# A change to a kernel

A Trainium2 kernel in raw Bass. Each change is traced through the code before it is run; then its result is given, and at the end why.

## The inputs

From the reference program:

~~~python
kernel_name = 'mk_pixart_resid_d1_seqx_r4_3ef942'
~~~

The reference program's inputs, by name, type and shape:

~~~text
x: float32 [8, 512, 256]
ctx_1024: float32 [8, 64, 256]
condB_tau: float32 [8]
fside_BxS2_0: float32 [8, 64]
L0_xcond_Wq: float32 [256, 256]
L0_xcond_bq: float32 [256]
L0_xcond_Wk: float32 [256, 256]
L0_xcond_bk: float32 [256]
L0_xcond_Wv: float32 [256, 256]
L0_xcond_bv: float32 [256]
L0_xcond_Wo: float32 [256, 256]
L0_xcond_bo: float32 [256]
L0_ffn_ln1_w: float32 [256]
L0_ffn_ln2_w: float32 [256]
L0_ffn_Wq: float32 [256, 256]
L0_ffn_bq: float32 [256]
L0_ffn_Wk: float32 [256, 64]
L0_ffn_bk: float32 [64]
L0_ffn_Wv: float32 [256, 64]
L0_ffn_bv: float32 [64]
L0_ffn_qn_w: float32 [16]
L0_ffn_kn_w: float32 [16]
L0_ffn_Wg: float32 [16, 16]
L0_ffn_bg: float32 [16]
L0_ffn_Wo: float32 [256, 256]
L0_ffn_bo: float32 [256]
L0_ffn_Wr: float32 [256, 8]
L0_ffn_br: float32 [8]
L0_ffn_W1: float32 [8, 256, 1024]
L0_ffn_b1: float32 [8, 1024]
L0_ffn_W2: float32 [8, 512, 256]
L0_ffn_b2: float32 [8, 256]
~~~

## The kernel

This version passes the check below. Parts that the changes do not touch are left out, as marked.

~~~python
from contextlib import ExitStack
import numpy as np
import concourse.bass as bass
from concourse import mybir
F32 = mybir.dt.float32
F32R = mybir.dt.float32r
BF16 = mybir.dt.bfloat16
I32 = mybir.dt.int32
U32 = mybir.dt.uint32
ALU = mybir.AluOpType
ACT = mybir.ActivationFunctionType
X = mybir.AxisListType.X
P = 128
B, L, D = 8, 512, 256
S = 64
H, E = 16, 16
KV = 4
HS = H + KV
QKV = (H + 2 * KV) * E
NE, HID = 8, 512
C = D // P
T = L // P
TT = B * T
N = B * L
NT = TT + NE - 1
PAIRS = H // 2
# ... lines 27 to 37 left out
CONST, CONST_N = columns([
    ("ident", P), ("causal", P), ("before", P), ("ones", P), ("same_head", P), ("row", P),
# ... lines 40 to 42 left out
PAR, PAR_N = columns([
    ("c_bo", D), ("bqkv", QKV), ("f_bo", D), ("ln2", D), ("qkn", KV * E), ("qn", KV * E), ("br", NE), ("c_bv", D),
    ("tau", B), ("c_bq", C), ("c_bk", C), ("bg", 1), ("ln1", C), ("Wg", P),
])
WGT, WGT_N = columns([("c_q", D), ("c_o", D), ("qkv", QKV), ("f_o", D), ("r", NE)])
CTX, CTX_N = columns([("c_k", D), ("c_v", D), ("ctx", B * S)])
class Steps:
    def __init__(self, sem, names):
        self.sem, self.names = sem, list(names)
        self.n = len(self.names)
        self.index = {name: i for i, name in enumerate(self.names)}
        assert len(self.index) == self.n
    def value(self, b, name):
        return b * self.n + (self.index[name] + 1)
def wait(eng, steps, b, name):
    v = steps.value(b, name)
    if isinstance(v, int) and v <= 0:
        return
    eng.wait_ge(steps.sem, v)
POINTS = 3 * PAIRS
AT = {"cs0": 0, "cs1": 1, "cT0": 2, "cs2": 3, "co0": 3, "cT1": 4, "cs3": 5, "co1": 5,
      "cT2": 6, "co2": 7, "cT3": 7, "co3": 8, "wo": 10, "ln2": 11, "y": 11, "h": 12, "hT": 13, "qkv0": 14, "qkv1": 15,
      "rope": 16, "norm": 17, "split": 18, "twice": 19, "st0": 21, "st1": 23}
# ... lines 66 to 71 stand in the diff
TILES4 = range(T)
ST0, ST1 = ["stk0", "stq0", "stq1", "stq2", "stq3"], ["stk1", "stq4", "stq5", "stq6", "stq7"]
ST_ACT = ST0[0::2] + ST1[1::2]
NEWTON = [f"{op}{k}" for k in range(3) for op in ("newton_a", "newton_b", "newton_c")]
FRONT_PE = in_order(AT, [(f"co{t}", [f"co{t}"]) for t in TILES4]
                    + [(f"cT{t}", [f"cT{t}0", f"cT{t}1"]) for t in TILES4]
                    + [(f"cs{t}", [f"cs{t}0", f"cs{t}1"]) for t in TILES4]
                    + [("wo", ["wo0", "wo1"]), ("hT", ["hT0", "hT1"]), ("qkv0", ["qkv0", "qkv1"]), ("qkv1", ["qkv2", "qkv3"]),
# ... lines 80 to 91 left out
HEAD_PE, HEAD_ACT = ["xT0", "xT1", "cq0", "cq1"], ["xT0", "xT1"]
HEAD_DVE = ["ln1_stats", "ln1_aggr", "xn", "cq0", "cq1"]
HEAD_POOL = ["ln1_eps", "ln1_rstd", "kbd", "vbd", "xbo"]
# ... lines 95 to 115 left out
SCORE_BANKS = 2
SCORE_BANK = {name: i % SCORE_BANKS for i, name in enumerate(UNITS)}
def before_in_ring(units, bank, name):
    same = [n for n in units if bank[n] == bank[name]]
# ... lines 120 to 128 left out
def build(nc, ins, out):
    with ExitStack() as ctx:
        def sb(name, shape, dt=F32):
            return ctx.enter_context(nc.sbuf_tensor(name, shape, dt))
        def sem(name):
            return ctx.enter_context(nc.semaphore(name))
        banks = ctx.enter_context(nc.psum_tensor("banks", [P, 8, L], F32))
        ps_s, ps_v, ps_f, ps_b = banks[:, 0:2], banks[:, 2:4], banks[:, 4:7], banks[:, 7]
        ps_up = banks[:, 0:4].rearrange("p (d half) n -> p d (half n)", d=2)
        const = sb("const", [P, CONST_N])
# ... lines 139 to 144 left out
        ln_eps, rms_eps = sb("ln_eps", [P, T]), sb("rms_eps", [P, T])
        sq = sb("sq", [P, PAIRS, L], F32R)
        sk = sb("sk", [P, 2, L], F32R)
        WEX = C * 2 * HID + HID // P * D
# ... lines 149 to 162 left out
        kT = take(C, B * S)
        kbd = take(C, PAIRS, S)
        v_all = take(B, D)
        vbd = take(PAIRS, 2 * E)
        x_in = take(T, D)
        xn = take(T, D)
# ... lines 169 to 172 left out
        cs = take(2, H * S)
# ... lines 174 to 180 left out
        par = take(PAR_N)
        wgt = take(C, WGT_N)
        x1 = take(2, T, D)
        y = take(2, T, D)
        qkv = take(T, QKV)
# ... lines 186 to 190 left out
        h2 = take(T, D)
        h2T = gate
        stats = take(3, T, 6)
        mv = take(3, T, 2)
        tiny = take(12, T)
# ... lines 196 to 202 left out
        assert used[0] <= ARENA, used[0]
        ctxw = arena[:, pt_at:pt_at + C * CTX_N].rearrange("p (c n) -> p c n", c=C)
        delta_r = arena[0:3, stack_at:stack_at + B * S]
        delta_s = arena[0:3, stack_at + B * S:stack_at + 2 * B * S]
        delta_parts = arena[0:3, stack_at + 2 * B * S:stack_at + 4 * B * S].bitcast(BF16).rearrange("p (k n) -> p k n", k=4)
        delta3 = sb("delta3", [3, B * S], BF16)
        ones3 = sb("ones3", [3, P], BF16)
        carrier = sb("carrier", [1, 2])
        def wait_apart(eng, steps, b, name):
            wait(eng, steps, b, name)
            if eng is nc.gpsimd:
# ... lines 214 to 216 left out
        def cst(name, rows=P):
            a, n = CONST[name]
            return const[0:rows, a:a + n]
        def prm(name, rows=P):
            a, n = PAR[name]
            return par[0:rows, a:a + n]
        def w(name):
            a, n = WGT[name]
            return wgt[:, :, a:a + n]
        def cx(name):
            a, n = CTX[name]
            return ctxw[:, :, a:a + n]
# ... lines 229 to 236 stand in the diff
        f_dve, f_pool = Steps(sem("front_dve"), FRONT_DVE), Steps(sem("front_pool"), FRONT_POOL)
        a_pe, a_act = Steps(sem("scores_pe"), UNITS), Steps(sem("probs_act"), UNITS)
        a_pool, v_pe = Steps(sem("masked_pool"), MASKS), Steps(sem("attended_pe"), ATTENDED)
        v_dve, n_dve = Steps(sem("values_dve"), ["v"]), Steps(sem("attention_dve"), ["rec0", "n0", "rec1", "n1"])
        b_pe, b_act = Steps(sem("back_pe"), BACK_PE), Steps(sem("back_act"), BACK_ACT)
# ... lines 242 to 248 stand in the diff
            if n in HEAD_PE:
                front_reader[n] = (h_act, n) if n in HEAD_ACT else (h_dve, n)
            elif n in FRONT_ACT:
                front_reader[n] = (f_act, n)
            elif n[:2] == "cs":
                front_reader[n] = (f_dve, "csub" + n[2:])
            elif n[:2] == "wo":
# ... lines 256 to 285 left out
        b2 = take2(NE, D)
        hot_at = at[0]
        res = take2(4, D)
        got = take2(2, 2 * D)
# ... lines 290 to 293 left out
        yo = take2(2, D)
        small = [take2(TT, NE) for _ in range(9)]
        rsmall = take2(12, TT + NE)
        assert at[0] <= ARENA, at[0]
# ... lines 298 to 305 left out
        g_pe, u_pe, t_pe, y_pe = (Steps(sem(name), ["done"]) for name in ("rows_T_pe", "up_pe", "hidden_T_pe", "down_pe"))
        g_act, sig_act, t_act = (Steps(sem(name), ["done"]) for name in ("rows_T_act", "sigmoid_act", "hidden_T_act"))
        ub_dve, hid_dve = (Steps(sem(name), ["done"]) for name in ("up_bias_dve", "hidden_dve"))
        yb_dve, out_dve = (Steps(sem(name), ["done"]) for name in ("down_bias_dve", "output_dve"))
        in_pool, out_pool = (Steps(sem(name), ["done"]) for name in ("rows_in_pool", "rows_out_pool"))
# ... lines 311 to 313 left out
        def expert_weights(sp, e):
            sp.dma_start(wex[:, e, 0:C * 2 * HID].rearrange("p (c n) -> p c n", c=C),
                         ins["W1"][e].rearrange("(c p) n -> p c n", p=P)).then_inc(w_ready[e], 16)
            sp.dma_start(wex[:, e, C * 2 * HID:WEX].rearrange("p (c n) -> p c n", c=HID // P),
                         ins["W2"][e].rearrange("(c p) n -> p c n", p=P)).then_inc(w_ready[e], 16)
        def early_loads(sp):
            for steps in (f_pe, f_act, f_dve, f_pool, h_pe, h_act, h_dve, h_pool):
                sp.wait_ge(steps.sem, B * steps.n)
            for e in range(EARLY):
                expert_weights(sp, e)
        def moe_loads(sp):
            sp.wait_ge(b_dve.sem, B * b_dve.n)
            sp.wait_ge(rows_stored, 32 * B)
            for e in range(NE):
                if e >= EARLY:
                    expert_weights(sp, e)
                sp.dma_start(b1[:, e, :], ins["b1"][e:e + 1, :].to_broadcast([P, 2 * HID])).then_inc(w_ready[e], 16)
                sp.dma_start(b2[:, e, :], ins["b2"][e:e + 1, :].to_broadcast([P, D])).then_inc(w_ready[e], 16)
        def pe_routing(pe):
            pe.wait_ge(r_dve, R_HOT)
            hot = small[2].rearrange("p t e -> p (t e)")
            nc.tensor.matmul(ps_f[:, 0, 0:TT * NE], cst("before"), hot, start=True, stop=True)
            nc.tensor.matmul(ps_f[:, 1, 0:TT * NE], cst("ones"), hot, start=True, stop=True).then_inc(r_pe, 1)
# ... lines 337 to 343 left out
        def dve_routing(dve):
            count = [0]
            def done(inst):
                count[0] += 1
                inst.then_inc(r_dve, 1)
                dve.wait_ge(r_dve, count[0])
            def over_e(v):
                return v.unsqueeze(2).to_broadcast([P, TT, NE])
            v = nc.vector
            tt = v.tensor_tensor
            wait(dve, b_dve, B - 1, "lg")
            dve.wait_ge(rows_stored, 32 * B)
            mx, rank = rsmall[:, 0, 0:TT], cst("rank")
# ... lines 357 to 359 left out
            done(tt(score, eq, rank.unsqueeze(1).to_broadcast([P, TT, NE]), ALU.mult))
            done(v.tensor_reduce(mx, score, X, ALU.max))
            done(tt(hot, score, over_e(mx), ALU.is_equal))
            assert count[0] == R_HOT
# ... lines 364 to 366 left out
            done(v.tensor_copy(tot, ps_f[:, 1, 0:TT * NE].rearrange("p (t e) -> p e t", e=NE)))
            cur, k = tot, 1
            for nxt in (et[1], et[2], et[1], et[2], et[1]):
                v.tensor_copy(nxt[:, :, 0:k], cur[:, :, 0:k])
                done(tt(nxt[:, :, k:], cur[:, :, k:], cur[:, :, 0:TT - k], ALU.add))
# ... lines 372 to 375 left out
            done(tt(et[3], run[:, :, TT - 1:TT].to_broadcast([P, NE, TT]), cst("tile_limit").unsqueeze(1).to_broadcast([P, NE, TT]), ALU.is_gt))
            tiles, first, first_row = rsmall[:, 1, 0:NE], rsmall[:, 2, 0:NE], rsmall[:, 3, 0:NE]
            done(v.tensor_reduce(tiles, et[3], X, ALU.add))
            square = small[7].rearrange("p t e -> p (t e)")[:, 0:NE * NE].rearrange("p (a b) -> p a b", a=NE)
            done(tt(square, tiles.unsqueeze(1).to_broadcast([P, NE, NE]), cst("earlier").rearrange("p (a b) -> p a b", a=NE), ALU.mult))
            done(v.tensor_reduce(first, square, X, ALU.add))
            done(v.tensor_scalar(first_row, first, float(P), None, ALU.mult))
            base = et[3]
            done(tt(base, before, first_row.unsqueeze(2).to_broadcast([P, NE, TT]), ALU.add))
            row_te = small[8]
            done(tt(row_te, ps_f[:, 0, 0:TT * NE].rearrange("p (t e) -> p t e", e=NE), base.rearrange("p e t -> p t e"), ALU.add))
            done(tt(row_te, row_te, hot, ALU.mult))
            row = rsmall[:, 4, 0:TT]
            done(v.tensor_reduce(row, row_te, X, ALU.add))
# ... lines 390 to 396 left out
            done(tt(tile_hot[:, :, 0, :], cst("tile_no").unsqueeze(1).to_broadcast([P, TT, NT + 1]),
                    tile_f.unsqueeze(2).to_broadcast([P, TT, NT + 1]), ALU.is_equal))
            done(v.tensor_scalar(tile_hot[:, :, 1, :], tile_hot[:, :, 0, :], cst("token")[:, 0:1], None, ALU.mult))
            done(tt(tile_hot[:, :, 2, :], tile_hot[:, :, 0, :], cst("tile_no")[:, 0:TT].unsqueeze(2).to_broadcast([P, TT, NT + 1]), ALU.mult))
            assert count[0] == R_TILE_HOT, count[0]
            for t in range(0, TT, HOT_CHUNK):
                done(tt(row_hot[:, t:t + HOT_CHUNK, :], cst("row").unsqueeze(1).to_broadcast([P, HOT_CHUNK, P]),
                        in_tile_f[:, t:t + HOT_CHUNK].unsqueeze(2).to_broadcast([P, HOT_CHUNK, P]), ALU.is_equal))
# ... lines 405 to 407 left out
            done(tt(cmp, cst("tile_no").unsqueeze(2).to_broadcast([P, nt1, NE]), first.unsqueeze(1).to_broadcast([P, nt1, NE]), ALU.is_ge))
            done(v.tensor_reduce(te, cmp, X, ALU.add))
            done(v.tensor_scalar(tile_expert[:], te, -1.0, None, ALU.add))
            dve.wait_ge(r_pe, 2)
            pad = rsmall[:, 11, 0:nt1]
            done(v.tensor_scalar(pad, ps_v[:, 0, 0:nt1], -float(OUT_OF_RANGE), float(OUT_OF_RANGE), ALU.mult, ALU.add))
            token = rsmall[:, 10, 0:nt1]
            done(v.tensor_scalar(token, ps_v[:, 0, 2 * nt1:3 * nt1], float(P), None, ALU.mult))
            done(tt(routed[:, 0, :], token, ps_v[:, 0, nt1:2 * nt1], ALU.add))
            done(tt(routed[:, 1, :], routed[:, 0, :], pad, ALU.add))
            assert count[0] == R_DONE, count[0]
        def tiles(eng, first, step, last):
# ... lines 420 to 423 left out
            with eng.Fori(2, loops) as k:
# ... lines 425 to 429 left out
        def done(eng, steps, j):
            wait(eng, steps, j, "done")
        def no_tile(j):
            return isinstance(j, int) and not 0 <= j < NT
        def expert(eng, j):
            return eng.value_load(tile_expert[0:1, bass.ds(j, 1)], min_val=0, max_val=NE - 1)
        def dma_done(eng, sems, k, d):
            n = 2 * k + d // 2 + 1
            if not (isinstance(n, int) and n <= 0):
                eng.wait_ge(sems[d % 2], n * 16)
        def rows_there(eng, k, d):
            dma_done(eng, rows_got, k, d)
        def stored(eng, k, d):
            dma_done(eng, out_stored, k, d)
        def y_bank(d):
            return ps_f[:, 2, 0:D] if d % 2 else ps_b[:, 0:D]
        def pe_moe(pe):
            pe.wait_ge(r_dve, R_DONE)
            def rows_T(j, k, d):
# ... lines 449 to 452 left out
                for c in range(C):
                    last = nc.tensor.transpose(ps_f[:, 0, c * P:(c + 1) * P], got[:, d % 2, c * P:(c + 1) * P], ident)
# ... lines 455 to 470 left out
            def hidden_T(j, d):
                done(pe, hid_dve, j)
                done(pe, t_act, j - 1)
                for c in range(HID // P):
                    last = nc.tensor.transpose(ps_f[:, 1, c * P:(c + 1) * P], sg[:, d % 2, c * P:(c + 1) * P], ident)
                last.then_inc(t_pe.sem, 1)
            def down(j, d):
# ... lines 478 to 482 left out
                for c in range(HID // P):
                    a = C * 2 * HID + c * D
                    last = nc.tensor.matmul(y_bank(d), actT[:, d % 2, c * P:(c + 1) * P],
                                            wex[:, bass.ds(e, 1), a:a + D].rearrange("p x n -> p (x n)"),
# ... lines 487 to 498 left out
        def act_moe(act):
            act.wait_ge(r_dve, R_DONE)
            def rows_T(j, d):
# ... lines 502 to 505 left out
                nc.scalar.activation(gT[:, d % 2, :, :].rearrange("p c n -> p (c n)"), ps_f[:, 0, 0:C * P], ACT.Copy).then_inc(g_act.sem, 1)
            def residual(j, k, d):
# ... lines 508 to 511 left out
                nc.scalar.activation(res[:, d % 4, :], got[:, d % 2, D:2 * D], ACT.Copy).then_inc(res_act.sem, 1)
            def hidden_T(j, d):
                done(act, t_pe, j)
                done(act, y_pe, j - 2)
                nc.scalar.activation(actT[:, d % 2, :], ps_f[:, 1, :], ACT.Copy).then_inc(t_act.sem, 1)
# ... lines 517 to 534 left out
        def dve_moe(dve):
            def hidden(j, d):
# ... lines 537 to 542 left out
                nc.vector.tensor_tensor(ub[:, d % 2, :], ps_up[:, d % 2, :], b1[:, bass.ds(e, 1), :].rearrange("p x n -> p (x n)"), ALU.add).then_inc(ub_dve.sem, 1)
                done(dve, sig_act, j)
                nc.vector.tensor_tensor(sg[:, d % 2, :], ub[:, d % 2, 0:HID], sg[:, d % 2, :], ALU.mult).then_inc(hid_dve.sem, 1)
            def output(j, k, d):
# ... lines 547 to 551 left out
                nc.vector.tensor_tensor(yo[:, d % 2, :], y_bank(d), b2[:, bass.ds(e, 1), :].rearrange("p x n -> p (x n)"), ALU.add).then_inc(yb_dve.sem, 1)
                done(dve, res_act, j)
                done(dve, yb_dve, j)
                nc.vector.tensor_tensor(yo[:, d % 2, :], yo[:, d % 2, :], res[:, d % 4, :], ALU.add).then_inc(out_dve.sem, 1)
# ... lines 556 to 593 left out
        def bank_free(eng, unit, b, head=True):
            prev, ago = before_in_bank(unit, head)
            st, name = front_reader[prev]
            wait(eng, st, b - ago, name)
        def fb(unit):
            return ps_f[:, FRONT_BANK[unit], :]
        def pe_transposes(unit, b, blocks, steps):
            for i, blk in enumerate(blocks):
# ... lines 602 to 608 stand in the diff
                                            start=(c == 0), stop=(c == C - 1))
            last.then_inc(su_pe, 1)
# ... lines 611 to 617 stand in the diff
                                                start=(c == 0), stop=(c == C - 1))
                last.then_inc(su_pe, 1)
        def pe_head(pe, p, b):
            if p == HEAD_AT["xT"]:
                wait(pe, h_dve, b, "xn")
                for c in range(C):
                    bank_free(pe, f"xT{c}", b)
                    pe_transposes(f"xT{c}", b, [xn[:, t, c * P:(c + 1) * P] for t in range(T)], h_pe)
            if p == HEAD_AT["cq"]:
                wait(pe, h_act, b, "xT1")
                for g in range(C):
                    bank_free(pe, f"cq{g}", b)
                    for c in range(C):
                        last = nc.tensor.matmul(fb(f"cq{g}"), w("c_q")[:, c, g * P:(g + 1) * P], xnT[:, c, :],
                                                start=(c == 0), stop=(c == C - 1))
                    last.then_inc(h_pe.sem, 1)
        def pe_front(pe, p, b, head):
            def at(stage):
                return p == AT[stage]
            def scores(t):
                if t == 0:
                    wait(pe, h_dve, b, "cq1")
                    wait(pe, h_pool, b, "kbd")
                for g in range(C):
                    bank_free(pe, f"cs{t}{g}", b)
                    nc.tensor.matmul(fb(f"cs{t}{g}"), cqT[:, g, t * P:(t + 1) * P], kbd[:, g, :, :].rearrange("p h s -> p (h s)"),
                                     start=True, stop=False)
                    nc.tensor.matmul(fb(f"cs{t}{g}").rearrange("p (h s) -> p h s", h=PAIRS), ones3[:],
                                     delta3[:, bass.ds(b * S, S)].unsqueeze(1).to_broadcast([3, PAIRS, S]),
# ... lines 647 to 652 left out
            def attended(t):
                wait(pe, f_act, b, f"cT{t}1")
                wait(pe, h_pool, b, "vbd")
                bank_free(pe, f"co{t}", b)
                for kind in range(2):
                    for j in range(PAIRS):
                        stationary = cst("pair_ones") if kind else vbd[:, j, :]
# ... lines 660 to 672 left out
            if at("wo"):
                wait(pe, f_dve, b, "co3")
                for k in range(2):
                    bank_free(pe, f"wo{k}", b)
                    for i in range(2):
                        t = 2 * k + i
                        for c in range(C):
                            last = nc.tensor.matmul(fb(f"wo{k}")[:, i * D:(i + 1) * D], coT[:, c, t * P:(t + 1) * P], w("c_o")[:, c, :],
# ... lines 681 to 687 left out
            for k in range(2):
                if at(f"qkv{k}"):
                    wait(pe, f_act, b, "hT1")
                    for t in (2 * k, 2 * k + 1):
                        bank_free(pe, f"qkv{t}", b)
                        for c in range(C):
                            last = nc.tensor.matmul(fb(f"qkv{t}")[:, 0:QKV], xnT[:, c, t * P:(t + 1) * P], w("qkv")[:, c, :],
# ... lines 695 to 703 left out
        def pe_scores(pe, b, s, u):
# ... lines 705 to 712 left out
            m, bank = s // 4, SCORE_BANK[f"s{s}{u}"]
            for x, kb, a, width in UNIT_PARTS[u]:
                last = nc.tensor.matmul(ps_s[:, bank, a:a + width], sk[x * 64:(x + 1) * 64, m, kb * P:(kb + 1) * P],
                                        sq[x * 64:(x + 1) * 64, s, kb * P:kb * P + width], start=True, stop=True)
            last.then_inc(a_pe.sem, 1)
        def pe_attended(pe, b, q, kb):
# ... lines 719 to 724 left out
            slot, ones = q % 2, cst("slot_ones")
# ... lines 726 to 733 left out
        def back_free(eng, unit, b):
            i = BACK_PE.index(unit)
            st, name = back_reader[BACK_PE[i - 1]]
            wait(eng, st, b if i else b - 1, name)
        def pe_back(pe, p, b):
            for c in range(C):
                if p == BACK_AT[f"z{c}"]:
                    back_free(pe, f"z{c}", b)
                    wait(pe, n_dve, b, f"n{c}")
                    nc.tensor.matmul(ps_b, wg, aoT[:, c, :], start=True, stop=True).then_inc(b_pe.sem, 1)
            for k in range(2):
                if p == BACK_AT[f"wo{k}"]:
                    wait(pe, b_dve, b, "gated")
                    back_free(pe, f"wo{k}", b)
                    for i in range(2):
                        t = 2 * k + i
                        for c in range(C):
                            last = nc.tensor.matmul(ps_b[:, i * D:(i + 1) * D], aoT[:, c, t * P:(t + 1) * P], w("f_o")[:, c, :],
# ... lines 752 to 774 left out
        def pe_iteration(pe, i, head, front, attn, back):
            for p in range(POINTS):
# ... lines 777 to 779 left out
                tile = attend_at(p, i, attn, back)
                if tile:
                    pe_attended(pe, *tile)
                if back:
                    pe_back(pe, p, i - 1)
                if front:
                    pe_front(pe, p, i + 1, head)
# ... lines 787 to 793 stand in the diff
            with eng.Fori(2, B - 2) as i:
                iteration(eng, i, True, True, True, True)
            iteration(eng, B - 2, False, True, True, True)
            iteration(eng, B - 1, False, False, True, True)
            iteration(eng, B, False, False, False, True)
        def act_evacuate(dst, unit, b, first=None):
            wait(nc.scalar, f_pe, b, unit)
            nc.scalar.activation(dst, fb(unit), ACT.Copy).then_inc(f_act.sem, 1)
        def act_head(act, p, b):
            if p == HEAD_AT["xT"]:
                wait(act, f_pe, b - 1, "qkv3")
                for c in range(C):
                    wait(act, h_pe, b, f"xT{c}")
                    nc.scalar.activation(xnT[:, c, :], fb(f"xT{c}"), ACT.Copy).then_inc(h_act.sem, 1)
        def act_front(act, p, b):
# ... lines 809 to 822 left out
            if at("h"):
                wait(act, f_dve, b, "y")
                wait(act, f_pool, b, "rms")
                for t in range(T):
                    last = nc.scalar.activation(xn[:, t, :], y[:, bass.ds(b % 2, 1), t, :].rearrange("p a d -> p (a d)"), ACT.Copy,
                                                scale=tiny[:, 5, t:t + 1])
# ... lines 829 to 832 left out
            if at("qkv1"):
                wait(act, f_dve, b, "qkv3")
                wait(act, f_dve, b - 1, "meansq")
                nc.scalar.activation(squares, qkv[:, :, 0:HS * E], ACT.Square).then_inc(f_act.sem, 1)
# ... lines 837 to 848 left out
        def st_evacuate(eng, n, b):
            wait(eng, f_pe, b, n)
            if n[2] == "k":
                m = int(n[3])
                wait(eng, a_pe, b - 1, f"s{4 * m + 3}{U - 1}")
                dst = sk[:, m, :]
            else:
                s = int(n[3])
                wait(eng, a_pe, b - 1, f"s{s}{U - 1}")
# ... lines 858 to 862 left out
        def act_attn(act, b, s, u):
# ... lines 864 to 867 left out
            nc.scalar.activation(pt[:, s % 4, UNIT_AT[u]:UNIT_AT[u + 1]], ps_s[:, SCORE_BANK[f"s{s}{u}"], 0:UNIT_AT[u + 1] - UNIT_AT[u]], ACT.Exp, scale=SCALE).then_inc(a_act.sem, 1)
        def act_back(act, p, b):
            for c in range(C):
                if p == BACK_AT[f"z{c}"]:
                    wait(act, b_pe, b - 1, "lg")
                    wait(act, b_pe, b, f"z{c}")
                    nc.scalar.activation(gate[:, c, :], ps_b, ACT.Tanh, bias=tiny[:, 6, 0:1], scale=0.5).then_inc(b_act.sem, 1)
# ... lines 875 to 878 left out
        def act_iteration(act, i, head, front, attn, back):
            for p in range(POINTS):
                if attn:
                    for u in POINT_UNITS[p % 3]:
                        act_attn(act, i, p // 3, u)
                if back:
                    act_back(act, p, i - 1)
                if front:
# ... lines 887 to 913 stand in the diff
            done(nc.vector.tensor_copy(delta_parts[:, 1, :], delta_s))
            done(nc.vector.tensor_tensor(delta_r, delta_s, delta_parts[:, 1, :], ALU.subtract))
            done(nc.vector.tensor_copy(delta_parts[:, 2, :], delta_r))
            done(nc.vector.tensor_scalar(delta_s, delta_parts[:, 0, :], cst("part", 3)[:, 0:1], None, ALU.mult))
# ... lines 918 to 924 stand in the diff
            last.then_inc(st.sem, 1)
            wait_apart(dve, st, b, names[0])
            for t in range(T):
                last = nc.vector.bn_aggr(mv[:, k, t, :], stats[:, k, t, :])
            last.then_inc(st.sem, 1)
        def dve_head(dve, p, b):
            if p == HEAD_AT["ln1"]:
                dve.wait_ge(x_loaded, b * 16 + 16)
                wait(dve, h_pool, b - 1, "ln1_rstd")
                dve_stats(dve, 0, lambda t: x_in[:, t, :], b, h_dve, ["ln1_stats"])
            if p == HEAD_AT["xn"]:
                wait(dve, h_pool, b, "ln1_rstd")
                wait(dve, f_pe, b - 1, "hT1")
                for t in range(T):
                    last = nc.vector.tensor_scalar(xn[:, t, :], x_in[:, t, :], mv[:, 0, t, 0:1], tiny[:, 1, t:t + 1], ALU.subtract, ALU.mult)
                last.then_inc(h_dve.sem, 1)
            if p == HEAD_AT["cq"]:
                wait(dve, f_pe, b - 1, "wo1")
                for g in range(C):
                    wait(dve, h_pe, b, f"cq{g}")
                    nc.vector.tensor_scalar(cqT[:, g, :], fb(f"cq{g}"), prm("c_bq")[:, g:g + 1], prm("tau")[:, bass.ds(b, 1)],
                                            ALU.add, ALU.mult).then_inc(h_dve.sem, 1)
        def dve_front(dve, p, b):
            def at(stage):
                return p == AT[stage]
            def softmax_shift(t):
                wait(dve, f_pe, b, f"cs{t}1")
                nc.vector.tensor_reduce(cmax[:, t % 2, :], ps_f[:, 0:C].rearrange("p g (h s) -> p (g h) s", h=PAIRS), X, ALU.max).then_inc(f_dve.sem, 1)
                wait(dve, f_dve, b, f"cmax{t}")
                wait(dve, f_pe, *((b, f"cT{t - 2}1") if t >= 2 else (b - 1, f"cT{t + 2}1")))
                for g in range(C):
                    nc.vector.tensor_tensor(cs[:, t % 2, g * L:(g + 1) * L].rearrange("p (h s) -> p h s", h=PAIRS),
                                            ps_f[:, g, :].rearrange("p (h s) -> p h s", h=PAIRS),
                                            cmax[:, t % 2, g * PAIRS:(g + 1) * PAIRS].unsqueeze(2).to_broadcast([P, PAIRS, S]),
# ... lines 959 to 971 left out
            if at("wo"):
                wait(dve, h_pool, b, "xbo")
                wait(dve, b_pool, b - 2, "res")
                for k in range(2):
                    wait(dve, f_pe, b, f"wo{k}")
                    nc.vector.tensor_tensor(x1[:, bass.ds(b % 2, 1), 2 * k:2 * k + 2, :].rearrange("p a t d -> p (a t) d"),
                                            fb(f"wo{k}").rearrange("p (t d) -> p t d", t=2), x_in[:, 2 * k:2 * k + 2, :],
                                            ALU.add).then_inc(f_dve.sem, 1)
# ... lines 980 to 982 left out
            if at("y"):
# ... lines 984 to 986 left out
                for t in range(T):
                    last = nc.vector.tensor_scalar(y[:, bass.ds(b % 2, 1), t, :].rearrange("p a d -> p (a d)"),
                                                   x1[:, bass.ds(b % 2, 1), t, :].rearrange("p a d -> p (a d)"),
                                                   mv[:, 1, t, 0:1], tiny[:, 3, t:t + 1], ALU.subtract, ALU.mult)
                last.then_inc(f_dve.sem, 1)
            for k in range(2):
                if not at(f"qkv{k}"):
# ... lines 994 to 997 left out
                for t in (2 * k, 2 * k + 1):
                    wait(dve, f_pe, b, f"qkv{t}")
                    nc.vector.tensor_tensor(qkv[:, t, :], fb(f"qkv{t}")[:, 0:QKV], prm("bqkv"), ALU.add).then_inc(f_dve.sem, 1)
            qk = qkv[:, :, 0:HS * E].rearrange("p t (h e) -> p t h e", e=E)
# ... lines 1002 to 1004 left out
            if at("rope"):
                wait(dve, f_dve, b, "qkv3")
                cos = cst("cos").rearrange("p (t e) -> p t e", t=T)
                for half in range(2):
                    last = nc.vector.tensor_tensor(ra[:, :, :, 8 * half:8 * half + 8], qk[:, :, :, 8 * half:8 * half + 8],
                                                   cos.unsqueeze(2).to_broadcast([P, T, HS, 8]), ALU.mult)
                last.then_inc(f_dve.sem, 1)
                wait(dve, f_act, b, "square")
                nc.vector.tensor_reduce(qk_ms, squares.rearrange("p t (h e) -> p (t h) e", e=E), X, ALU.add).then_inc(f_dve.sem, 1)
                wait(dve, f_dve, b, "meansq")
                nc.vector.tensor_scalar(qk_ms, qk_ms, 1.0 / E, RMS_EPS, ALU.mult, ALU.add).then_inc(f_dve.sem, 1)
# ... lines 1016 to 1018 left out
                nc.vector.tensor_scalar(qk_rs.bitcast(I32), qk_rs.bitcast(I32), -1.0, float(0x5F375A86), ALU.mult, ALU.add).then_inc(f_dve.sem, 1)
                before = "guess"
                for k in range(3):
# ... lines 1022 to 1026 left out
                    nc.vector.scalar_tensor_tensor(qk_rs, qk_t, 1.5, qk_rs, ALU.add, ALU.mult).then_inc(f_dve.sem, 1)
                    before = f"newton_c{k}"
            if at("norm"):
                wait(dve, f_pool, b, "rope")
                wait(dve, f_dve, b, "newton_c2")
                nc.vector.tensor_tensor(flat_a.rearrange("p (h e) -> p h e", e=E), flat_a.rearrange("p (h e) -> p h e", e=E),
                                        qk_rs.unsqueeze(2).to_broadcast([P, T * HS, E]), ALU.mult).then_inc(f_dve.sem, 1)
                wait(dve, f_dve, b, "qnorm")
                keys = rope_a[:, :, H * E:HS * E]
                nc.vector.tensor_tensor(keys, keys, prm("qkn").unsqueeze(1).to_broadcast([P, T, KV * E]), ALU.mult).then_inc(f_dve.sem, 1)
# ... lines 1037 to 1053 left out
        def dve_values(dve, b):
            wait(dve, f_dve, b, "qkv3")
            wait(dve, v_pe, b - 1, ATTENDED[-1])
            for t in range(T):
                last = nc.vector.tensor_copy(v_pad[:, t, :, E:2 * E], qkv[:, t, HS * E:].rearrange("p (g e) -> p g e", e=E))
# ... lines 1059 to 1066 left out
        def dve_back(dve, p, b):
            fg, fa = gate[:, :, :].rearrange("p c n -> p (c n)"), aoT[:, :, :].rearrange("p c n -> p (c n)")
            if p == BACK_AT["gated"]:
                wait(dve, b_act, b, "gate1")
                nc.vector.scalar_tensor_tensor(fa, fg, 1.0, fa, ALU.add, ALU.mult).then_inc(b_dve.sem, 1)
            yb = y[:, bass.ds(b % 2, 1), :, :].rearrange("p a t d -> p (a t) d")
            for k in range(2):
                if p == BACK_AT[f"wo{k}"]:
                    wait(dve, f_pool, b, "ybo")
                    wait(dve, b_pe, b, f"wo{k}")
                    nc.vector.tensor_tensor(yb[:, 2 * k:2 * k + 2, :], ps_b.rearrange("p (t d) -> p t d", t=2), yb[:, 2 * k:2 * k + 2, :],
                                            ALU.add).then_inc(b_dve.sem, 1)
# ... lines 1079 to 1082 left out
            if p == BACK_AT["h2"]:
# ... lines 1084 to 1087 left out
                for t in range(T):
                    last = nc.vector.tensor_scalar(h2[:, t, :], yb[:, t, :], tiny[:, 10, t:t + 1], None, ALU.mult)
                last.then_inc(b_dve.sem, 1)
            if p == BACK_AT["lg"]:
                wait(dve, b_pe, b, "lg")
                nc.vector.tensor_tensor(logits[:, bass.ds(b * T, T), :], ps_b[:, 0:T * NE].rearrange("p (t e) -> p t e", t=T),
                                        prm("br").unsqueeze(1).to_broadcast([P, T, NE]), ALU.add).then_inc(b_dve.sem, 1)
        def dve_iteration(dve, i, head, front, attn, back):
            for p in range(POINTS):
# ... lines 1097 to 1104 left out
                    dve_front(dve, p, i + 1)
                if back:
                    dve_back(dve, p, i - 1)
                if head:
                    dve_head(dve, p, i + 2)
        def pool_setup(pool):
            nc.gpsimd.memset(ln_eps[:], LN_EPS)
# ... lines 1112 to 1118 stand in the diff
            nc.gpsimd.tensor_tensor(dst, src, eps, ALU.add).then_inc(steps.sem, 1)
            wait(nc.gpsimd, steps, b, names[0])
# ... lines 1121 to 1132 stand in the diff
                                                   cst("head_of").unsqueeze(2).to_broadcast([P, PAIRS, S]), ALU.mult)
                last.then_inc(h_pool.sem, 1)
                wait(pool, f_pe, b - 1, "co3")
                nc.gpsimd.tensor_tensor(vbd.rearrange("p j (x e) -> p j x e", x=2), v_all[:, bass.ds(b, 1), :].rearrange("p a (j x e) -> p (a j) x e", x=2, e=E),
                                        cst("half").unsqueeze(1).unsqueeze(3).to_broadcast([P, PAIRS, 2, E]), ALU.mult).then_inc(h_pool.sem, 1)
            if p == HEAD_AT["xn"]:
                wait(pool, h_dve, b, "xn")
                nc.gpsimd.tensor_tensor(x_in, x_in, prm("c_bo").unsqueeze(1).to_broadcast([P, T, D]), ALU.add).then_inc(h_pool.sem, 1)
        def pool_front(pool, p, b):
# ... lines 1142 to 1145 left out
            if at("ln2"):
                wait(pool, f_dve, b, "ln2_aggr")
                rsqrt(tiny[:, 3, :], mv[:, 1, :, 1], ln_eps[:], f_pool, b, ["ln2_eps"])
                wait(pool, f_pool, b, "ln2_rstd")
                ew(tiny[:, 4, :], tiny[:, 3, :], tiny[:, 3, :], ALU.mult)
                wait(pool, f_pool, b, "rstd2")
                ew(tiny[:, 11, :], tiny[:, 4, :], mv[:, 1, :, 1], ALU.mult)
                wait(pool, f_pool, b, "meansq")
                rsqrt(tiny[:, 5, :], tiny[:, 11, :], rms_eps[:], f_pool, b, ["rms_eps"])
            if at("hT"):
                wait(pool, f_act, b, "h")
                yb = y[:, bass.ds(b % 2, 1), :, :].rearrange("p a t d -> p (a t) d")
                ew(yb, yb, prm("f_bo").unsqueeze(1).to_broadcast([P, T, D]), ALU.add)
            if at("rope"):
                wait(pool, f_dve, b, "qkv3")
                qk = qkv[:, :, 0:HS * E].rearrange("p t (h e) -> p t h e", e=E)
                rb = rope_b[:, :, :].rearrange("p t (h e) -> p t h e", e=E)
                for lo, hi, name in ((0, 8, "negsin"), (8, 0, "sin")):
                    ew(rb[:, :, :, lo:lo + 8], qk[:, :, :, hi:hi + 8],
                       cst(name).rearrange("p (t e) -> p t e", t=T).unsqueeze(2).to_broadcast([P, T, HS, 8]), ALU.mult)
                wait(pool, f_pool, b, "sin2")
                wait(pool, f_dve, b, "cosmul")
                ew(rope_a[:, :, :], rope_a[:, :, :], rope_b[:, :, :], ALU.add)
        def pool_mask(pool, b, s, v):
# ... lines 1170 to 1174 left out
            nc.gpsimd.tensor_tensor(d, d, cst("causal").unsqueeze(1).unsqueeze(1).to_broadcast([P, 2, d.shape[2], P]), ALU.mult).then_inc(a_pool.sem, 1)
        def pool_back(pool, p, b):
# ... lines 1177 to 1180 left out
            if p == BACK_AT["rms"]:
                wait(pool, b_dve, b, "aggr")
                ew(tiny[:, 7, :], mv[:, 2, :, 0], mv[:, 2, :, 0], ALU.mult)
                wait(pool, b_pool, b, "msq")
                ew(tiny[:, 8, :], tiny[:, 7, :], mv[:, 2, :, 1], ALU.add)
                wait(pool, b_pool, b, "ms")
                rsqrt(tiny[:, 10, :], tiny[:, 8, :], rms_eps[:], b_pool, b, ["rms_eps"])
            if p == BACK_AT["res"]:
                wait(pool, b_dve, b, "h2")
                ew(yb, xb, yb, ALU.add)
            if p == BACK_AT["weight"]:
                wait(pool, b_dve, b, "h2")
                ew(h2, h2, prm("ln2").unsqueeze(1).to_broadcast([P, T, D]), ALU.mult)
        def pool_iteration(pool, i, head, front, attn, back):
            for p in range(POINTS):
                if attn:
                    pool_mask(pool, i, p // 3, p % 3)
                if back:
                    pool_back(pool, p, i - 1)
                if front:
                    pool_front(pool, p, i + 1)
                if head:
                    pool_head(pool, p, i + 2)
# ... lines 1204 to 1214 stand in the diff
            def store_rows(b):
                rows = rows_dram[bass.ds(b * L, L), :].rearrange("(t p) d -> p t d", p=P)
                wait(sp, b_pool, b, "h2w")
                sp.dma_start(rows[:, :, 0:D], h2).then_inc(rows_stored, 16)
                wait(sp, b_pool, b, "res")
# ... lines 1220 to 1225 stand in the diff
                store_rows(b - 2)
            early_loads(sp)
            store_rows(B - 2)
            store_rows(B - 1)
# ... lines 1230 to 1235 stand in the diff
            pe_routing(pe)
# ... lines 1237 to 1248 stand in the diff
        @block.gpsimd
# ... lines 1250 to 1255 stand in the diff
    p, t = np.arange(P), np.arange(T)
    inv_freq = (1.0 / 10000.0 ** (np.arange(0, E, 2, dtype=np.float32) / E)).astype(np.float32)
    angle = ((t[None, :, None] * P + p[:, None, None]).astype(np.float32) * inv_freq).astype(np.float32)
    rows = {
        "ident": np.eye(P), "causal": p[:, None] <= p[None, :], "before": p[:, None] < p[None, :], "ones": np.ones((P, P)),
        "same_head": p[:, None] // E == p[None, :] // E, "row": np.tile(p, (P, 1)),
        "head_of": p[:, None] // E == np.arange(PAIRS), "half": p[:, None] // S == np.arange(2),
# ... lines 1263 to 1268 left out
        "pair_ones": p[:, None] // S == np.arange(2 * E) // E,
# ... lines 1270 to 1272 left out
def kernel(**inputs):
# ... lines 1274 to 1285 left out
    par = {
        "c_bo": row(c["bo"]), "bqkv": row(np.concatenate([f["bq"][cols], f["bk"], f["bv"]])), "f_bo": row(f["bo"]), "ln2": row(f["ln2_w"]),
        "qkn": row(np.tile(f["kn_w"], KV)), "qn": row(np.tile(f["qn_w"], KV)), "br": row(f["br"]), "c_bv": row(c["bv"]),
        "tau": row(a["condB_tau"]), "c_bq": col(c["bq"]), "c_bk": col(c["bk"]),
        "bg": np.tile(f["bg"], PAIRS)[:, None], "ln1": col(f["ln1_w"]), "Wg": np.tile(f["Wg"], (PAIRS, PAIRS)),
    }
    wgt = np.concatenate([c["Wq"].T, c["Wo"].T, f["Wq"][:, cols], f["Wk"], f["Wv"], f["Wo"][rows_o, :], f["Wr"]], axis=1)
    ctxw = np.concatenate([c["Wk"].T, c["Wv"].T, a["ctx_1024"].reshape(B * S, D).T], axis=1)
    arrays = {
        "x": a["x"].reshape(N, D), "const": shape_constants(), "par": np.concatenate([par[name] for name in PAR], axis=1),
        "delta": a["fside_BxS2_0"].reshape(1, -1), "wgt": wgt, "ctxw": ctxw, "W1": f["W1"], "W2": f["W2"], "b1": f["b1"], "b2": f["b2"],
# ... lines 1297 to 1299 left out
    ins = {k: nc.dram_tensor(f"in_{k}", v.shape, mybir.dt.from_np(v.dtype), kind="ExternalInput").ap() for k, v in arrays.items()}
    out = nc.dram_tensor("out", (N, D), F32, kind="ExternalOutput").ap()
    build(nc, ins, out)
    r = run_bass_kernel_spmd(nc, [{f"in_{k}": v for k, v in arrays.items()}], core_ids=[0])
    return r.results[0]["out"].reshape(B, L, D)
~~~

## The check

Each version is built for the chip and then run in the instruction-level simulator with its race detector on. The run must end, and the outputs must be finite and agree with the reference within bounds. A version can fail by a data race, a semaphore race, a deadlock, NaN or inf, wrong values, a read of memory that it has not written, or a refusal by the build. The simulator fills memory that was never written with NaN and refuses most reads of bytes that still belong to an earlier tile.

## Change 1, to the kernel above

~~~diff
--- before.py
+++ after.py
@@ -66,6 +66,7 @@
 for t in range(T):
     AT[f"exp{t}"] = AT[f"cs{t}"] + 1
 HEAD_AT = {"ln1": 14, "kbd": 15, "xn": 15, "xT": 17, "cq": 18}
+HEAD_POINTS = sorted(set(HEAD_AT.values()))
 BACK_AT = {"z0": 4, "z1": 6, "gated": 6, "wo0": 7, "wo1": 8, "rms": 9, "h2": 9, "res": 9, "weight": 10, "hT0": 14, "hT1": 16, "lg": 18}
 def in_order(at, stages):
     return [name for p in range(POINTS) for stage, names in stages if at[stage] == p for name in names]
@@ -229,8 +230,8 @@
         ident = cst("ident")
         wg = prm("Wg")
         rows_dram = nc.dram_tensor("rows_scratch", (N, 2 * D), F32, kind="Internal").ap()
-        SETUP_LOADS = 5
-        SETUP_DVE = 2 + B + 15
+        SETUP_WEIGHTS = 15
+        SETUP_DVE = SETUP_WEIGHTS + C + B
         f_pe, f_act = Steps(sem("front_pe"), FRONT_PE), Steps(sem("front_act"), FRONT_ACT)
         h_pe, h_act = Steps(sem("head_pe"), HEAD_PE), Steps(sem("head_act"), HEAD_ACT)
         h_dve, h_pool = Steps(sem("head_dve"), HEAD_DVE), Steps(sem("head_pool"), HEAD_POOL)
@@ -242,7 +243,7 @@
         b_dve, b_pool = Steps(sem("back_dve"), BACK_DVE), Steps(sem("back_pool"), BACK_POOL)
         x_loaded = sem("x_loaded")
         rows_stored = sem("rows_stored")
-        loaded = sem("loaded")
+        const_loaded, weights_loaded, context_loaded = sem("const_loaded"), sem("weights_loaded"), sem("context_loaded")
         su_pe, su_dve, su_pool = sem("setup_pe"), sem("setup_dve"), sem("setup_pool")
         front_reader = {}
         for n in BANKED:
@@ -602,7 +603,8 @@
                 last = nc.tensor.transpose(fb(unit)[:, i * P:(i + 1) * P], blk, ident)
             last.then_inc(steps.sem, 1)
         def pe_setup(pe):
-            pe.wait_ge(loaded, 16 * SETUP_LOADS)
+            pe.wait_ge(context_loaded, 16)
+            wait(pe, h_dve, 0, "cq1")
             for g in range(C):
                 for c in range(C):
                     last = nc.tensor.matmul(ps_f[:, g, :], cx("c_k")[:, c, g * P:(g + 1) * P], cx("ctx")[:, c, :],
@@ -611,7 +613,7 @@
             for b in range(B):
                 bank = ps_s[:, b % SCORE_BANKS, 0:D]
                 if b >= SCORE_BANKS:
-                    pe.wait_ge(su_dve, 2 + b - SCORE_BANKS + 1)
+                    pe.wait_ge(su_dve, SETUP_WEIGHTS + C + b - SCORE_BANKS + 1)
                 for x in range(2):
                     for c in range(C):
                         last = nc.tensor.matmul(bank[x * S:(x + 1) * S, :], cx("ctx")[:, c, b * S:(b + 1) * S], cx("c_v")[:, c, :],
@@ -787,7 +789,6 @@
                 if head:
                     pe_head(pe, p, i + 2)
         def pipeline(eng, iteration):
-            iteration(eng, -2, True, False, False, False)
             iteration(eng, -1, True, True, False, False)
             iteration(eng, 0, True, True, True, False)
             iteration(eng, 1, True, True, True, True)
@@ -887,27 +888,18 @@
                     act_front(act, p, i + 1)
                 if head:
                     act_head(act, p, i + 2)
-        def dve_setup(dve):
-            count = [0]
+        def dve_steps(dve, count):
             def done(inst, then=True):
                 count[0] += 1
                 inst.then_inc(su_dve, 1)
                 if then:
                     dve.wait_ge(su_dve, count[0])
-            dve.wait_ge(loaded, 16 * SETUP_LOADS)
-            dve.wait_ge(su_pe, 1)
-            for g in range(C):
-                done(nc.vector.tensor_scalar(kT[:, g, :], ps_f[:, g, :], prm("c_bk")[:, g:g + 1], None, ALU.add), False)
-            for b in range(B):
-                dve.wait_ge(su_pe, 2 + b)
-                bank = ps_s[:, b % SCORE_BANKS, 0:D]
-                done(nc.vector.tensor_tensor(v_all[:, b, :], bank, prm("c_bv"), ALU.add), False)
-            done(nc.vector.tensor_tensor(wgt[:, :, WGT["qkv"][0]:WGT["qkv"][0] + QKV], w("qkv"),
-                                    prm("ln1").unsqueeze(2).to_broadcast([P, C, QKV]), ALU.mult))
-            done(nc.vector.tensor_scalar(w("f_o"), w("f_o"), 0.5, None, ALU.mult))
-            done(nc.vector.tensor_tensor(prm("qkn"), prm("qkn"), prm("qn"), ALU.mult))
-            done(nc.vector.tensor_tensor(wg, prm("Wg"), cst("same_head"), ALU.mult))
-            done(nc.vector.tensor_scalar(tiny[:, 6, 0:1], prm("bg"), 0.5, None, ALU.mult))
+            return done
+        def dve_setup_weights(dve):
+            count = [0]
+            done = dve_steps(dve, count)
+            dve.wait_ge(const_loaded, 32)
+            dve.wait_ge(weights_loaded, 32)
             done(nc.vector.tensor_scalar(delta_r, delta_r, SCALE, None, ALU.mult))
             done(nc.vector.tensor_copy(delta_parts[:, 0, :], delta_r))
             done(nc.vector.tensor_tensor(delta_s, delta_r, delta_parts[:, 0, :], ALU.subtract))
@@ -918,7 +910,22 @@
             done(nc.vector.scalar_tensor_tensor(delta_r, delta_parts[:, 1, :], cst("part", 3)[:, 1:2], delta_s, ALU.mult, ALU.add))
             done(nc.vector.scalar_tensor_tensor(delta3[:], delta_parts[:, 2, :], cst("part", 3)[:, 2:3], delta_r, ALU.mult, ALU.add))
             done(nc.vector.memset(ones3[:], 1.0))
-            assert count[0] == SETUP_DVE
+            done(nc.vector.tensor_tensor(w("qkv"), w("qkv"), prm("ln1").unsqueeze(2).to_broadcast([P, C, QKV]), ALU.mult))
+            done(nc.vector.tensor_scalar(w("f_o"), w("f_o"), 0.5, None, ALU.mult))
+            done(nc.vector.tensor_tensor(prm("qkn"), prm("qkn"), prm("qn"), ALU.mult))
+            done(nc.vector.tensor_tensor(wg, prm("Wg"), cst("same_head"), ALU.mult))
+            done(nc.vector.tensor_scalar(tiny[:, 6, 0:1], prm("bg"), 0.5, None, ALU.mult))
+            assert count[0] == SETUP_WEIGHTS, count[0]
+        def dve_setup_context(dve):
+            count = [SETUP_WEIGHTS]
+            done = dve_steps(dve, count)
+            dve.wait_ge(su_pe, 1)
+            for g in range(C):
+                done(nc.vector.tensor_scalar(kT[:, g, :], ps_f[:, g, :], prm("c_bk")[:, g:g + 1], None, ALU.add), False)
+            for b in range(B):
+                dve.wait_ge(su_pe, 2 + b)
+                done(nc.vector.tensor_tensor(v_all[:, b, :], ps_s[:, b % SCORE_BANKS, 0:D], prm("c_bv"), ALU.add), False)
+            assert count[0] == SETUP_DVE, count[0]
         def dve_stats(dve, k, src, b, st, names):
             for t in range(T):
                 last = nc.vector.bn_stats(stats[:, k, t, :], src(t))
@@ -1112,7 +1119,8 @@
             nc.gpsimd.memset(rms_eps[:], RMS_EPS)
             nc.gpsimd.memset(half_power[:], -0.5).then_inc(su_pool, 1)
             nc.gpsimd.memset(v_pad, 0.0).then_inc(su_pool, 1)
-            pool.wait_ge(su_dve, 2)
+        def pool_scale_keys(pool):
+            pool.wait_ge(su_dve, SETUP_WEIGHTS + C)
             nc.gpsimd.tensor_scalar(kT.rearrange("p c n -> p (c n)"), kT.rearrange("p c n -> p (c n)"), SCALE, 0.0,
                                     ALU.mult, ALU.add).then_inc(su_pool, 1)
         def rsqrt(dst, src, eps, steps, b, names):
@@ -1121,12 +1129,12 @@
             nc.gpsimd.tensor_tensor(dst, dst, half_power[:], ALU.pow).then_inc(steps.sem, 1)
         def pool_head(pool, p, b):
             if p == HEAD_AT["ln1"]:
+                wait(pool, h_dve, b, "ln1_aggr")
+                rsqrt(tiny[:, 1, :], mv[:, 0, :, 1], ln_eps[:], h_pool, b, ["ln1_eps"])
+            if p == HEAD_AT["kbd"]:
                 if isinstance(b, int) and b == 0:
                     pool.wait_ge(su_pool, 3)
                     pool.wait_ge(su_dve, SETUP_DVE)
-                wait(pool, h_dve, b, "ln1_aggr")
-                rsqrt(tiny[:, 1, :], mv[:, 0, :, 1], ln_eps[:], h_pool, b, ["ln1_eps"])
-            if p == HEAD_AT["kbd"]:
                 wait(pool, f_pe, b - 1, "cs31")
                 for g in range(C):
                     last = nc.gpsimd.tensor_tensor(kbd[:, g, :, :], kT[:, g, bass.ds(b * S, S)].unsqueeze(1).to_broadcast([P, PAIRS, S]),
@@ -1204,11 +1212,6 @@
         block = ctx.enter_context(nc.Block())
         @block.sync
         def _(sp):
-            sp.dma_start(const[:], ins["const"]).then_inc(loaded, 16)
-            sp.dma_start(par, ins["par"]).then_inc(loaded, 16)
-            sp.dma_start(delta_r, ins["delta"].to_broadcast([3, B * S])).then_inc(loaded, 16)
-            sp.dma_start(ctxw, ins["ctxw"].rearrange("(c p) n -> p c n", p=P)).then_inc(loaded, 16)
-            sp.dma_start(wgt, ins["wgt"].rearrange("(c p) n -> p c n", p=P)).then_inc(loaded, 16)
             def load_x(b):
                 wait(sp, f_dve, b - 1, "x1_1")
                 sp.dma_start(x_in, ins["x"][bass.ds(b * L, L), :].rearrange("(t p) d -> p t d", p=P)).then_inc(x_loaded, 16)
@@ -1220,6 +1223,11 @@
                 half = b % 2
                 sp.dma_start(rows[:, :, D:2 * D], y[:, bass.ds(half, 1), :, :].rearrange("p a t d -> p (a t) d")).then_inc(rows_stored, 16)
             load_x(0)
+            sp.dma_start(const[:], ins["const"]).then_inc(const_loaded, 16)
+            sp.dma_start(par, ins["par"]).then_inc(const_loaded, 16)
+            sp.dma_start(delta_r, ins["delta"].to_broadcast([3, B * S])).then_inc(weights_loaded, 16)
+            sp.dma_start(wgt, ins["wgt"].rearrange("(c p) n -> p c n", p=P)).then_inc(weights_loaded, 16)
+            sp.dma_start(ctxw, ins["ctxw"].rearrange("(c p) n -> p c n", p=P)).then_inc(context_loaded, 16)
             load_x(1)
             with sp.Fori(2, B) as b:
                 load_x(b)
@@ -1230,6 +1238,10 @@
             moe_loads(sp)
         @block.tensor
         def _(pe):
+            pe.wait_ge(const_loaded, 32)
+            pe.wait_ge(weights_loaded, 32)
+            for p in HEAD_POINTS:
+                pe_head(pe, p, 0)
             pe_setup(pe)
             pe.wait_ge(su_dve, SETUP_DVE)
             pipeline(pe, pe_iteration)
@@ -1237,12 +1249,18 @@
             pe_moe(pe)
         @block.scalar
         def _(act):
+            for p in HEAD_POINTS:
+                act_head(act, p, 0)
             act.wait_ge(su_dve, SETUP_DVE)
             pipeline(act, act_iteration)
             act_moe(act)
         @block.vector
         def _(dve):
-            dve_setup(dve)
+            for p in HEAD_POINTS:
+                if p == HEAD_AT["cq"]:
+                    dve_setup_weights(dve)
+                dve_head(dve, p, 0)
+            dve_setup_context(dve)
             pipeline(dve, dve_iteration)
             dve_routing(dve)
             dve_moe(dve)
@@ -1250,6 +1268,10 @@
         def _(pool):
             assert pool is nc.gpsimd
             pool_setup(pool)
+            for p in HEAD_POINTS:
+                if p == HEAD_AT["kbd"]:
+                    pool_scale_keys(pool)
+                pool_head(pool, p, 0)
             pipeline(pool, pool_iteration)
             pool_moe(pool)
 def shape_constants():
~~~

### Trace

1. Hunks in order.
 - `HEAD_POINTS` is the sorted set {14, 15, 17, 18}.
 - `SETUP_WEIGHTS = 15`; `SETUP_DVE = 15 + 2 + 8 = 25`, the same total as `2 + B + 15`.
 - Semaphore `loaded` becomes `const_loaded`, `weights_loaded` and `context_loaded`.
 - `pe_setup` waits on the context and on `h_dve` "cq1"; its bank-reuse threshold changes (ps_f 0-1, ps_s 0-1).
 - `pipeline` loses iteration -2.
 - `dve_setup` splits into weights (delta, ones3, wgt, par, tiny 6) and context (kT, v_all).
 - `pool_setup` loses its `su_dve` wait; the key scaling becomes `pool_scale_keys`.
 - `pool_head` moves the b == 0 waits from "ln1" to "kbd".
 - The sync queue loads x first, then the five setup tensors.
 - PE, ACT, DVE and Pool each run head 0 explicitly before the pipeline.

2. DMA counts. `const` and `par` give `const_loaded` 32; delta and wgt give `weights_loaded` 32; ctxw gives 16. Each wait asks for the full total. The Trainium skill's DMA page says that only the full increment shows landed data, and no wait uses a partial total. `load_x(0)` gives 16 on `x_loaded`, and `load_x(1)` waits for `f_dve` batch 0 "x1_1", so the DVE wait for 16 has one possible source. This closes.

3. Does head 0 have a cycle?
 - DVE at 14 waits `x_loaded >= 16`, then does stats and aggr (h_dve 1, 2). The wait on `h_pool` for batch -1 is -5 + 2 = -3, which is skipped.
 - Pool at 14 needs h_dve 2 and yields h_pool 1, 2.
 - DVE at 15 needs h_pool 2 and yields "xn" = 3.
 - PE at 17 needs 3 and yields h_pe 1, 2. ACT yields h_act 1, 2. PE at 18 needs h_act 2 and yields h_pe 3, 4.
 - DVE runs the weight setup and then both cq operations, h_dve 4, 5.
 - `pe_setup` needs h_dve 5. Pool at 15 waits `su_dve >= 17`, which comes after `su_pe >= 1`.
 - Pool then waits `su_pool >= 3` and `su_dve >= 25`, with all three `su_pool` increments already issued.
 No arrow goes back from DVE, PE or ACT of head 0 to Pool's "kbd". PE's kbd wait is in `pe_front`, later. No deadlock.

4. `su_dve` values. The weight setup has 10 delta/ones steps under the old arithmetic (15 less the five weight steps), plus five moved steps: 15. The two kT steps give 16, 17 and the eight v steps 18..25. For b = 2, PE waits 15 + 2 + 0 + 1 = 18, the reader of bank 0 at b = 0. For b = 7 it waits 23, the reader of b = 5. `pool_scale_keys` waits 17, both kT halves. The counts are right.

5. PSUM. Can setup matmuls into `ps_f[:, g, :]` hit a head bank still being read? `wait(pe, h_dve, 0, "cq1")` follows both cq evacuations, and the cq matmuls followed `h_act` "xT1". So ACT and DVE have finished with the head banks. PE then waits `su_dve >= 25` before the pipeline, so kT and v reads are over before front banks are reused. ACT holds the same wait. This closes.

6. Are setup constants ready for head 0? PE waits for both const and weights before the transposes (ident) and cq (c_q). DVE reads `c_bq` and `tau` after `dve_setup_weights`, which has waited on both. Pool reads `c_bo`, `head_of` and `half` after `su_dve >= 25`, so after those loads. The DVE scaling of the `qkv` and `f_o` columns of wgt runs beside PE's read of `c_q`; these are different columns of the WGT layout. This closes.

7. Arena aliases. ctxw sits at `pt_at` and the delta buffers at `stack_at`, and head 0 now writes xn, xnT and cqT while these loads run. In steady state pt is written during attention while `act_head` and `dve_head` write those same buffers, so a pt that shares them is not plausible. The lines that fix `pt_at`, `stack_at` and some sizes are left out. The printed lines show no overlap.

8. Head 0 as a replacement for iteration -2. The removed iteration ran only `head` with i + 2 = 0; the new loops run it for b = 0 on all four engines, over every point where a head stage exists. Iteration -1 next takes head 1 and front 0. The head total stays B per semaphore, so `sp.wait_ge(steps.sem, B * steps.n)` is reachable. This closes.

9. Pool's first rsqrt. Who orders the memsets before it? `pool_setup` issues `nc.gpsimd.memset(ln_eps[:], LN_EPS)` with no increment, then rms_eps, then half_power (su_pool 1), then v_pad (su_pool 2). At point 14 the next Pool work is `wait(pool, h_dve, b, "ln1_aggr")` and `nc.gpsimd.tensor_tensor(dst, src, eps, ALU.add)` with eps = `ln_eps[:]`. In the old code `pool.wait_ge(su_pool, 3)` stood before that add, and it covered the memsets ahead of the key scaling. It now stands under "kbd", after the rsqrt.

10. Could another wait order it? The h_dve chain is `x_loaded`, stats, aggr; the DVE waits there on nothing from Pool, since the batch -1 wait is skipped. So no semaphore path leads from the ln_eps memset to its first reader. `half_power` fares better: the pow comes after `wait(nc.gpsimd, steps, b, names[0])` on the add, which was issued behind the memset.

11. Does queue order on Pool suffice? The Trainium skill's GPSIMD page says that completion does not hold back the next Pool instruction, and that a wait on the producer's completion semaphore is to be put between them. Its measured stale case is across cores; here each core reads its own partitions, so the silicon hazard is weaker. The kernel, however, puts a self-wait before every printed dependent Pool pair: `wait(pool, f_pool, b, "rstd2")`, `wait(pool, b_pool, b, "msq")`, `wait(pool, f_pool, b, "sin2")`. The passing version also kept this one through `su_pool`. A detector that works from semaphores sees a write and a read of ln_eps with nothing between them, on every schedule. rms_eps is first read in the front, after the `su_pool >= 3` wait, and v_pad is also first used later.

12. Weighing. Counts, banks, loads and the head 0 chain close. The one open place is the ln_eps read by the first add on Pool, which lost its self-wait, and it is met very early in the run. The doubt is whether the detector treats same-engine, same-partition Pool accesses as ordered. The forecast is a data race on ln_eps.

Verdict before the run: it fails with a data race (chance of passing: 30 in 100).

### Result

The version failed with a data race.

~~~text
RaceCondition: Single-core race (core 0)
READ(ln_eps) without proper synchronization with prior op WRITE(ln_eps) which is Pool instruction #5, but this READ is only synchronized with Pool instructions through #4.
Prior Instruction I-8246 :  PL Memset out=[dt.float32@ln_eps_set:[[4, 128], [1, 4]]] mode=Const constant=925353388 
Current Instruction I-8251 :  PL TensorTensor wait:S[head_dve]>=2 out=[dt.float32@arena_set+43019:[[45600, 128], [1, 4]]] in=[dt.float32@arena_set+42992:[[45600, 128], [2, 4]], dt.float32@ln_eps_set:[[4, 128], [1, 4]]] op=AluOpType.add  update:S[head_pool]++1
~~~

## Trying a fix

Steps 9 to 11 found this. The READ is I-8251, the `rsqrt` add on `ln_eps`; the WRITE is I-8246, Pool #5, its memset. The read carries only `head_dve` >= 2 and covers Pool through #4. A Pool wait on `su_pool` must stand before head 0.

~~~diff
--- before.py
+++ after.py
@@ -1120,4 +1120,5 @@
             nc.gpsimd.memset(half_power[:], -0.5).then_inc(su_pool, 1)
             nc.gpsimd.memset(v_pad, 0.0).then_inc(su_pool, 1)
+            pool.wait_ge(su_pool, 2)
         def pool_scale_keys(pool):
             pool.wait_ge(su_dve, SETUP_WEIGHTS + C)
~~~

`half_power` and `v_pad` raise `su_pool` to 2 behind the `ln_eps` and `rms_eps` memsets, so the wait covers all four and needs no other engine. The third increment comes from the key scaling, after this wait, so no count is ambiguous and the later wait for 3 still closes. The main risk is a hidden overlap of head 0's buffers with the setup loads at `stack_at` or `pt_at`, whose lines are left out. Chance of passing: 77 in 100.

The patched version passed the check.

The pass confirms that a Pool wait for 2 on `su_pool`, placed after the memsets, removes the race; the patched version was not run on a chip. It cures the fault and keeps the whole change. The feared overlap with the setup loads did not show. The first head reads no `v_pad`, so the wait for 2 also orders its Pool part after a memset that it does not need. The `b == 0` case under "ln1" in `pool_head` is another place for the wait.

## Why change 1 failed

The deciding rule comes from the message: for the race detector, program order on Pool does not order a read after a write; a wait or an explicit drain must cover the writer. Before the change, `pool.wait_ge(su_pool, 3)` stood before this rsqrt for `b == 0` and protected it.

Chip harm is unclear. Both operands span 128 partitions, so each core reads what it wrote itself. The Trainium skill's GPSIMD page reports stale reads across different cores. A chip was not run.

The trace in hindsight. The forecast was right. Steps 9 and 10 decided it and hold: the moved `su_pool` wait, and an `h_dve` chain with no path from the memset. Recounted: 15 + 2 + 8 = 25, thresholds 18 and 23, and -3 for the skipped wait all hold. Step 7 rested on left-out lines and called a shared pt "not plausible", a guess. The patched version's pass settles, for the simulator, the doubts on loads, banks, head order and aliases. The result also settles step 12's doubt: the detector does not treat these Pool accesses as ordered. It leaves open step 10's point that `half_power` was safe without the repair (not run).

To carry over. When a change moves a semaphore wait later in an engine's stream, list every earlier write or read that the wait also covered, those of the same engine included, and check that each conflicting access that now comes before the wait is still ordered after them in another way.
